# Vision tower: per-image recurrent mixer followed by top-2 routed expert MLPs

A Trainium2 kernel in raw Bass, and a series of changes to it. Each change is traced through the code, then its result is given.

Five engines run their own instruction streams, ordered by semaphores. A software-pipelined mixer phase moves each image through projection, normalisation, gated recurrence, routing and a shared MLP over successive `step` calls. An expert phase then walks routed rows in blocks of `BLK`, with each expert's block range read from `bounds`. TensorE multiplies F32R high and low parts, ScalarE applies the GELU, VectorE forms the low activations and gated results, and GPSIMD loads the next expert's weights, forms their low parts by subtraction and adds result rows into `out` by indirect DMA. On VectorE and GPSIMD, waits made through `dve_wait` or `pool_wait` with a register value are followed by a one-element write into a `carrier` tensor.

## The inputs

The reference program's inputs, by name, type and shape:

~~~text
x: float32 [16, 64, 256, 4]
cls_tok: float32 [1, 1, 256]
L0_tok_Wq_w: float32 [64, 64]
L0_tok_Wq_b: float32 [64]
L0_tok_Wk_w: float32 [64, 64]
L0_tok_Wk_b: float32 [64]
L0_tok_Wv_w: float32 [64, 64]
L0_tok_Wv_b: float32 [64]
L0_tok_w_bias: float32 [256, 256]
L0_tok_out_w: float32 [256, 256]
L0_tok_out_b: float32 [256]
L0_tok_ln_g: float32 [256]
L0_tok_ln_b: float32 [256]
L0_tok_local_mask: bool [256, 256]
L0_attn_W_in: float32 [256, 256]
L0_attn_b_in: float32 [256]
L0_attn_W_r: float32 [256, 256]
L0_attn_b_r: float32 [256]
L0_attn_W_i: float32 [256, 256]
L0_attn_b_i: float32 [256]
L0_attn_W_out: float32 [256, 256]
L0_attn_b_out: float32 [256]
L0_attn_log_a: float32 [256]
L0_ffn_Wfc_s: float32 [256, 1024]
L0_ffn_bfc_s: float32 [1024]
L0_ffn_Wproj_s: float32 [1024, 256]
L0_ffn_bproj_s: float32 [256]
L0_ffn_Wr: float32 [256, 8]
L0_ffn_Wfc: float32 [8, 256, 1024]
L0_ffn_bfc: float32 [8, 1024]
L0_ffn_Wproj: float32 [8, 1024, 256]
L0_ffn_bproj: float32 [8, 256]
~~~

## The kernel

This version passes the check below. Parts that the changes do not touch are left out, as marked.

~~~python
import concourse.bass as bass
from concourse import mybir
from contextlib import ExitStack
def vit_tower(nc, x, cls_tok, w_proj, bias_t, mask_t, out_w, ln_g, ln_b, w_in, w_r, w_i,
              w_out, b_in, b_r, b_i, b_out, log_a, w_route, fc_w, fc_b, pj_w, pj_b, out):
    F32, F32R, I32, U32, U8 = (mybir.dt.float32, mybir.dt.float32r, mybir.dt.int32,
                               mybir.dt.uint32, mybir.dt.uint8)
    ALU, ACT, AX = mybir.AluOpType, mybir.ActivationFunctionType, mybir.AxisListType
    P = 128
    NIMG, C, LH = x.shape
    H = w_proj.shape[1]
    L = LH // H
    D = C
    M = H * D
    LT, FT = L // P, M // P
    KA = C + 1
    NE = w_route.shape[1]
    HID = fc_w.shape[2]
    HT = HID // P
    BLK = L
    TOK = NIMG * L + 1
    SEQ = L + 1
    CLS_ROW = NIMG * SEQ
    TAIL_ROW = CLS_ROW + 1
    LIST_BLKS = (TOK + BLK - 1) // BLK + 1
    LIST = LIST_BLKS * BLK
    DUMP = NE * LIST
    SBLK = NIMG + 1
    MIN_BLKS = 2
    MAX_BLK = 2 * TOK // BLK + MIN_BLKS * NE
    FIRST_E, GATE_DIFF, GATE2, OUT_ROW = M, M + 1, M + 2, M + 3
    W = M + 4
    EPS = 1e-5
    BIG = 3e38
    v_rows = nc.dram_tensor("v_rows", (DUMP + 2 * P, W), F32, kind="Internal").ap()
    ctx = ExitStack()
    with ctx:
        memory = ctx
        def sb(name, shape, dt=F32):
            return memory.enter_context(nc.sbuf_tensor(name, shape, dt))
        def sem(name):
            return ctx.enter_context(nc.semaphore(name))
        def ps(name, shape):
            return ctx.enter_context(nc.psum_tensor(name, shape, F32))
        ident = sb("ident", [P, P])
        ones_pp = sb("ones_pp", [P, P])
        before = sb("before", [P, P])
        minus_half = sb("minus_half", [P, 2])
        eps = sb("eps", [P, 2])
        carrier = {k: sb(f"carrier_{k}", [1, 1]) for k in
                   ("dve", "end", "count", "pool", "start", "y", "set", "stage")}
        iota_i = sb("iota_i", [P, NE], I32)
        iota_m = sb("iota_m", [P, NE])
        list_i = sb("list_i", [P, NE], I32)
        list_f = sb("list_f", [P, NE])
        lines_i = sb("lines_i", [P, 3, 2], I32)
        lines_f = sb("lines_f", [P, 3, 2])
# ... lines 58 to 70 left out
        G_SLOTS = 4
        g_act = sb("g_act", [P, G_SLOTS, BLK])
        GH = sb("GH", [P, HT, BLK], F32R)
        GL = sb("GL", [P, HT, BLK], F32R)
        XH = [sb(f"xh{i}", [P, FT, BLK], F32R) for i in range(2)]
        XL = [sb(f"xl{i}", [P, FT, BLK], F32R) for i in range(2)]
# ... lines 77 to 93 left out
        slots = [sb(f"slots{i}", [P, 2, LT], U32) for i in range(2)]
        cnt_i = sb("cnt_i", [P, NE], I32)
        cnt_s = sb("cnt_s", [P, NE], I32)
        ends_i = sb("ends_i", [P, NE], I32)
        cnt = {k: sb(f"c_{k}", [P, NE]) for k in ("size", "n", "blocks", "end", "start", "skip")}
        bounds = sb("bounds", [P, NE + 1], I32)
        where = sb("where", [P, MAX_BLK + 1])
        hop = sb("hop", [P, NE, MAX_BLK + 1])
        where_i = sb("where_i", [P, MAX_BLK + 1], I32)
        CXH = sb("CXH", [P, FT, 2], F32R)
        CXL = sb("CXL", [P, FT, 2], F32R)
        c_h1 = sb("c_h1", [1, M])
        c_y = sb("c_y", [1, M])
# ... lines 107 to 127 left out
        X = [sb(f"x{i}", [KA, LH]) for i in range(2)]
        E = sb("E", [P, LT, 2 * M])
        tanh_q = sb("tanh_q", [P, LT, M])
        XR = [sb(f"xr{i}", [P, LT, M]) for i in range(2)]
        rden = sb("rden", [P, LT, M])
        Y = sb("Y", [P, LT, M])
        YT = sb("YT", [P, FT, L])
        H0 = [sb(f"h0_{i}", [P, LT, M]) for i in range(2)]
        H1 = [sb(f"h1_{i}", [P, LT, M]) for i in range(2)]
        U = sb("U", [P, LT, M])
        V = [sb(f"v{i}", [P, LT, W]) for i in range(2)]
        UTH = sb("UTH", [P, FT, L], F32R)
        UTL = sb("UTL", [P, FT, L], F32R)
        TR = sb("TR", [P, FT, L])
        TI = sb("TI", [P, FT, L])
        A = sb("A", [P, FT, L])
        S = sb("S", [P, FT, L])
        HS = sb("HS", [P, FT, L])
# ... lines 146 to 165 left out
        CV = sb("CV", [P, W])
# ... lines 167 to 169 left out
        R = sb("R", [P, 2, W])
# ... lines 171 to 237 left out
        DEPTH = 5
        PEEL = DEPTH + DEPTH % 2
# ... lines 240 to 249 left out
        def live(n):
            return not isinstance(n, int) or 0 <= n < NIMG
        def after(eng, semaphore, value):
            if not isinstance(value, int) or value > 0:
                eng.wait_ge(semaphore, value)
        def at_most(value, limit):
            return min(value, limit) if isinstance(value, int) else value
        CONSTS = 14
        CLS_MASK, CLS_ROUTE, ROUTE = 16, 28, 16
        def dve_wait(dve, semaphore, value, use="dve"):
            dve.wait_ge(semaphore, value)
            if not isinstance(value, int):
                dve.memset(carrier[use][:], 0.0)
        def pool_wait(pool, semaphore, value, use="pool"):
            pool.wait_ge(semaphore, value)
            if not isinstance(value, int):
                half = minus_half[0:1, 0:1]
                return pool.tensor_tensor(carrier[use][:], half, half, ALU.add)
        def flat(buf):
            return buf[:].rearrange("p a b -> p (a b)")
        def over_lt(a):
            return a[:].unsqueeze(1).to_broadcast([P, LT, a.shape[1]])
        def over_e(a):
            return a.unsqueeze(2).to_broadcast([P, LT, NE])
        W_LOADS = 5
        GATE_W = (w_r, w_i, w_in)
# ... lines 276 to 310 left out
            def step(t, par):
                if live(t) and not (isinstance(t, int) and t < 2):
                    load_x(t, par)
                if live(t - 5):
                    store_base(sp, t - 5)
            return step
        def experts_sync(sp):
# ... lines 318 to 339 left out
            with sp.Fori(1, end) as b:
                source = sp.value_load(where_i[0:1, bass.ds(b, 1)], min_val=0,
                                       max_val=NE * LIST_BLKS - 1)
                load_rows(b, source)
            sp.wait_ge(pt_ready, end)
            sp.wait_ge(info_read, end)
            sp.dma_start(R[:], rows(0)).then_inc(rows_loaded, 16)
            sp.wait_ge(added, end * 32 + 32)
            sp.wait_ge(rows_loaded, end * 16 + 16)
            sp.dma_start(c_y[:], out[CLS_ROW:CLS_ROW + 1, :]).then_inc(cls_out, 16)
            sp.wait_ge(cls_out, 16)
# ... lines 351 to 361 left out
        def pj_of(g):
            return expert_of(pj_w, g).rearrange("(j p) m -> p j m", p=P)
        def load_stage(pool, g):
            if not isinstance(g, int) or g > 0:
                pool_wait(pool, w_split, g, "stage")
            pool.dma_start(stage1[:], fc_of(g)).then_inc(staged, 16)
            pool.dma_start(stage2[:], pj_of(g)).then_inc(staged, 16)
        def load_high(pool, g, i):
            if not isinstance(g, int) or g > 1:
                pool_wait(pool, expert_done, g - 1, "set")
            pool.dma_start(W1H[i][:], fc_of(g)).then_inc(high_loaded, 16)
            pool.dma_start(W2H[i][:], pj_of(g)).then_inc(high_loaded, 16)
            pool.dma_start(fcb[i][:], expert_of(fc_b, g)).then_inc(biases_loaded[i], 16)
            pool.dma_start(pjb[i][:], expert_of(pj_b, g).to_broadcast([P, M])
                           ).then_inc(biases_loaded[i], 16)
        PARTS = 4
        def split_low(pool, g, i, part=None):
            if part in (None, 0):
                pool.wait_ge(staged, g * 32 + 32)
                pool.wait_ge(high_loaded, g * 32 + 32)
            for q in range(PARTS) if part is None else (part,):
                stage, high, low = ((stage1, W1H, W1L), (stage2, W2H, W2L))[q * 2 // PARTS]
                n = 2 * FT * HID // PARTS
                cols = slice((q % (PARTS // 2)) * n, (q % (PARTS // 2) + 1) * n)
                last = pool.tensor_tensor(flat(low[i])[:, cols], flat(stage)[:, cols],
                                          flat(high[i])[:, cols].bitcast(F32), ALU.subtract)
            if part in (None, PARTS - 1):
                last.then_inc(w_split, 1)
        def inv_std(pool, i, n):
            pool.wait_ge(mv_done[i], LT * (n + 1))
# ... lines 392 to 399 left out
        def mixer_pool(pool):
            pool.memset(minus_half[:], -0.5).then_inc(consts, 1)
            pool.memset(eps[:], EPS).then_inc(consts, 1)
            pool.memset(ones_pp[:], 1.0).then_inc(consts, 1)
            pool.memset(ident[:], 0.0).then_inc(consts, 1)
            pool.memset(zeros[:], 0.0).then_inc(consts, 1)
            pool.memset(tail_rows[:], 0.0).then_inc(consts, 1)
            pool.memset(CV[:], 0.0).then_inc(consts, 1)
            pool.wait_ge(consts, 7)
            pool.affine_select(out=ident[:], in_=ident[:], compare_op=ALU.not_equal, fill=1.0,
                               base=0, pattern=[[-1, P]], channel_multiplier=1).then_inc(consts, 1)
            pool.affine_select(out=before[:], in_=ones_pp[:], compare_op=ALU.is_gt, fill=0.0,
                               base=0, pattern=[[1, P]], channel_multiplier=-1).then_inc(consts, 1)
            pool.iota(iota_i[:], [[1, NE]], base=-NE, channel_multiplier=0).then_inc(consts, 1)
            pool.iota(list_i[:], [[LIST, NE]], base=0, channel_multiplier=0).then_inc(consts, 1)
            pool.iota(block_i[:], [[1, MAX_BLK + 1]], base=0, channel_multiplier=0
                      ).then_inc(consts, 1)
            pool.iota(lines_i[:, 0], [[P, 2]], base=DUMP, channel_multiplier=1)
            pool.iota(lines_i[:, 1], [[P, 2]], base=TAIL_ROW, channel_multiplier=1
                      ).then_inc(consts, 1)
            pool.iota(lines_i[:, 2], [[P, 2]], base=1, channel_multiplier=1).then_inc(consts, 1)
            pool.wait_ge(consts, CONSTS)
            for a in range(2):
                pool.dma_start(out[TAIL_ROW + a * P:TAIL_ROW + (a + 1) * P, :], zeros[:, a, :]
                               ).then_inc(added, 16)
            def cls_inv_std(i, count):
                pool.wait_ge(cls_dve, count)
                pool.tensor_tensor(c_ve[i][:, 0:1], c_mv[i][:, 1:2], eps[0:1, 0:1], ALU.add
                                   ).then_inc(cls_pool, 1)
# ... lines 429 to 436 left out
            for i in range(3):
                pool.tensor_tensor(gates_l[i][:], gates_raw[i], gates_h[i][:].bitcast(F32),
                                   ALU.subtract).then_inc(gate_w_split, 1)
            def step(t, par):
                if live(t - 3):
                    inv_std(pool, 2, t - 3)
                if live(t - 1):
                    n = t - 1
                    h0 = H0[1 - par]
                    inv_std(pool, 0, n)
                    if isinstance(n, int) and n == 0:
                        pool.wait_ge(w_loaded, 16 * W_LOADS)
                        pool.wait_ge(lnb_loaded, 16)
                    for i, (bc, semaphore, done) in enumerate((
                            (lng_bc, (hn_done, LT * (n + 1)), hg_done),
                            (lnb_bc, (hg_done, n + 1), h0_done))):
                        pool.wait_ge(*semaphore)
                        pool.tensor_tensor(h0[:], h0[:], over_lt(bc), (ALU.mult, ALU.add)[i]
                                           ).then_inc(done, 1)
                    inv_std(pool, 1, n)
                    pool.wait_ge(u_ready, LT * (n + 1))
                    pool.tensor_tensor(h0[:], h0[:], over_lt(bout_bc), ALU.add
                                       ).then_inc(h0b_done, 1)
                if isinstance(t, int) and t == 1:
                    cls_inv_std(1, 9)
                for g, part in {1: ((0, 0), (0, 1)), 2: ((0, 2),), 3: ((0, 3),),
                                4: ((1, 0), (1, 1)), 5: ((1, 2), (1, 3))
                                }.get(t if isinstance(t, int) else None, ()):
                    split_low(pool, g, g, part)
                if isinstance(t, int) and t == 3:
                    pool.wait_ge(seconds_stored, 16 * NE)
                    pool.wait_ge(cls_slots, 1)
                    for k in range(2):
                        scatter(pool, CV[:], slots[1][:, k, 0:1], cls_scattered)
                    load_high(pool, 1, 1)
                    load_stage(pool, 1)
                if live(t - 4):
                    n = t - 4
                    pool_wait(pool, slots_ready, n + 1)
                    for k in range(2):
                        for lt in range(LT):
                            scatter(pool, V[par][:, lt, :], slots[par][:, k, lt:lt + 1],
                                    scattered[par])
            return step
        def experts_pool(pool):
            load_stage(pool, 2)
            def add_rows(b):
                pool.wait_ge(carried, b * 2 + 1)
                pool_wait(pool, added, b * 32 + 32).then_inc(carried, 1)
                pool.wait_ge(carried, b * 2 + 2)
                pool_wait(pool, y_done, b * 2 + (2 * SBLK + 2), "y").then_inc(carried, 1)
                for a in range(2):
                    pool.indirect_dma_start(
                        out=out, out_offset=bass.IndirectOffsetOnAxis(ap=rows_to[:, a:a + 1],
                                                                      axis=0),
                        in_=yb[:, a, :], in_offset=None, compute_op=ALU.add).then_inc(added, 16)
            def expert(g, i, first, end, prefetch):
                if prefetch:
                    load_high(pool, g + 1, 1 - i)
                add_rows(first)
                if prefetch:
                    split_low(pool, g + 1, 1 - i)
                if prefetch == 2:
                    load_stage(pool, g + 2)
                with pool.Fori(first + 1, end) as b:
                    add_rows(b)
            def limits(g):
                first = pool.value_load(bounds[0:1, bass.ds(g - 1, 1)], min_val=0,
                                        max_val=MAX_BLK - MIN_BLKS)
                end = pool.value_load(bounds[0:1, bass.ds(g, 1)], min_val=MIN_BLKS,
                                      max_val=MAX_BLK)
                return first, end
            pool.wait_ge(bounds_ready, 1)
            pool.wait_ge(cls_stored, 16)
            pool.wait_ge(base_stored, 16 * NIMG)
            pool.tensor_tensor(carrier["start"][:], minus_half[0:1, 0:1], minus_half[0:1, 0:1],
                               ALU.add).then_inc(carried, 1)
            with pool.Fori(0, NE // 2 - 1) as pair:
                for i in (1, 0):
                    g = pair * 2 + (2 - i)
                    expert(g, i, *limits(g), 2)
            expert(NE - 1, 1, *limits(NE - 1), 1)
            expert(NE, 0, *limits(NE), 0)
        def split_product(pe, dst, w, cols, x, width=None):
            parts = [(a, b, k) for a, b in halves for k in range(FT)]
            for q, (a, b, k) in enumerate(parts):
                rhs = x[b][:, k, :] if width is None else x[b][:, k, 0:width]
                last = pe.matmul(dst, w[a][:, k, cols], rhs, start=(q == 0),
                                 stop=(q == len(parts) - 1))
            return last
        def fc(pe, b, i, j, xs, banks):
            if j >= len(banks):
                pe.wait_ge(gelu_done, b * HT + (j - len(banks) + 1))
            split_product(pe, banks[j % len(banks)], (W1H[i], W1L[i]), slice(j * P, (j + 1) * P), xs
                          ).then_inc(fc_ready, 1)
# ... lines 532 to 539 left out
        LAG = 3
        def mixer_tensor(pe):
# ... lines 542 to 548 left out
            def cls_a():
                pe.wait_ge(consts, CONSTS)
                pe.wait_ge(cls_dve, 3)
                columns(c_u, ps_ip[:, 0, :]).then_inc(cls_pe, 1)
                pe.wait_ge(gate_w_split, 6)
                pe.wait_ge(cls_dve, 4)
                for i in range(3):
                    for e in range(FT):
                        dst = ps_ri[:, i // 2, ((i % 2) * FT + e) * 2:((i % 2) * FT + e) * 2 + 2]
                        last = split_product(pe, dst, (gates_h[i], gates_l[i]),
                                             slice(e * P, (e + 1) * P), (c_uh, c_ul))
                last.then_inc(cls_pe, 1)
            def cls_b():
                pe.wait_ge(cls_dve, 7)
                pe.wait_ge(hx_done, 1)
                for k in range(FT):
                    last = pe.matmul(ps_h[0:1, 0, :], c_h[:, k:k + 1], wout_sb[:, k, :],
                                     start=(k == 0), stop=(k == FT - 1))
                last.then_inc(cls_pe, 1)
            def cls_c():
                pe.wait_ge(cls_dve, 10)
                pe.wait_ge(b_done, FT)
                columns(CV, ps_ip[:, 0, :]).then_inc(cls_pe, 1)
                pe.wait_ge(cls_dve, 11)
                pe.wait_ge(prep, 8)
                pe.wait_ge(tanh_done, FT)
                for q, (b, k) in enumerate([(b, k) for b in range(2) for k in range(FT)]):
                    last = pe.matmul(ps_lg[0:2, 0, :], (CXH, CXL)[b][:, k, :], route_hl[:, k, :],
                                     start=(q == 0), stop=(q == 2 * FT - 1))
                last.then_inc(cls_pe, 1)
            def cls_d():
                pe.wait_ge(route_dve, CLS_MASK)
                pe.wait_ge(tanh_done, 2 * FT)
                pe.matmul(ps_tot, ones_r[:], rmask[:, 0, :], start=True, stop=True
                          ).then_inc(cls_pe, 1)
            def head_view(par, lt, h):
                return X[par].rearrange("c (l h) -> c l h", h=H)[:, lt * P:(lt + 1) * P, h]
            def project(n, par, lt):
                pe.wait_ge(x_loaded[par], 8 * (n - par) + 16)
                after(pe, ekv_done, LT * n + lt)
                if lt == 0 and live(n - 5):
                    pe.wait_ge(gelu_done, HT * (n - 4))
                for h in range(H):
                    last = pe.matmul(ps_proj[:, h, :], head_view(par, lt, h), wproj[:, h, :],
                                     start=True, stop=True)
                last.then_inc(proj_ready, 1)
            def transposes(src):
                for lt in range(LT):
                    for f in range(FT):
                        last = pe.transpose(ps_t[:, f, lt * P:(lt + 1) * P],
                                            src[:, lt, f * P:(f + 1) * P], ident[:])
                return last
# ... lines 601 to 615 left out
            def input_gate(n, e):
# ... lines 617 to 620 left out
                split_product(pe, ps_ip[:, e, :], (gates_h[2], gates_l[2]),
                              slice(e * P, (e + 1) * P), (UTH, UTL)).then_inc(ip_ready, 1)
            def transpose_v(n, t, par):
                pe.wait_ge(v_ready, LT * (n + 1))
# ... lines 625 to 629 left out
            def transpose_u(n):
                pe.wait_ge(u_ready, LT * (n + 1))
                after(pe, vl_done, n - 1)
                transposes(U).then_inc(uT_ps, 1)
# ... lines 634 to 637 left out
                        pe.matmul(ps_rank[:, lt, :], (before_r if k == lt else ones_r)[:],
                                  rmask[:, k, :], start=(k == 0), stop=(k == lt))
                for k in range(LT):
                    last = pe.matmul(ps_tot, ones_r[:], rmask[:, k, :], start=(k == 0),
                                     stop=(k == LT - 1))
                last.then_inc(rank_ready, 1)
            pe.wait_ge(proj_loaded, 16)
            pe.wait_ge(ones_in_x, 2)
            def step(t, par):
                if live(t):
                    project(t, par, 0)
                if live(t - 1):
                    n = t - 1
                    if isinstance(n, int) and n == 0:
                        pe.wait_ge(consts, CONSTS)
                    pe.wait_ge(y_ready, n + 1)
                    after(pe, ul_done, n)
                    transposes(Y).then_inc(yT_ps, 1)
                if live(t - 4):
                    n = t - 4
                    pe.wait_ge(vl_done, n + 1)
# ... lines 659 to 670 left out
                    pe.wait_ge(hx_done, at_most(n + 2, NIMG))
                    for lt in range(LT):
                        for k in range(FT):
                            last = pe.matmul(ps_h[:, lt, :], HS[:, k, lt * P:(lt + 1) * P],
                                             wout_sb[:, k, :], start=(k == 0), stop=(k == FT - 1))
                    last.then_inc(attn_ready, 1)
                if live(t):
                    project(t, par, 1)
                if live(t - 1):
                    n = t - 1
                    if isinstance(n, int) and n == 0:
                        pe.wait_ge(w_loaded, 16 * W_LOADS)
                    pe.wait_ge(yT_sb, n + 1)
                    after(pe, h1_done, n - 1)
                    if isinstance(n, int) and n == 1:
# ... lines 686 to 705 left out
                for j in range(HT + LAG):
                    if j < HT and live(n):
                        if j == 0 and isinstance(n, int) and n == 0:
                            pe.wait_ge(w_split, 1)
                        if j == 0 and not live(t):
                            pe.wait_ge(gelu_done, HT * n)
                        fc(pe, n, 0, j, (XH[par], XL[par]), fc_loop)
                    if j == 1 and live(n):
# ... lines 714 to 724 left out
                        elif j == LAG:
                            after(pe, y_done, 2 * n)
                        project_hidden(pe, n, 0, j - LAG, y_loop)
                    if j == 5 and live(t - 2):
                        gate_pair(t - 2, 1)
                    if j == 6 and isinstance(t, int) and t == 1:
                        cls_a()
                    if j == 7 and live(t - 1):
                        transpose_u(t - 1)
                if isinstance(t, int) and t == 1:
                    cls_b()
                if isinstance(t, int) and t == 2:
                    cls_c()
                if isinstance(t, int) and t == 3:
                    cls_d()
            return step
        def experts_tensor(pe):
            def transpose_rows(b):
                pe.wait_ge(rows_loaded, b * 16 + 16)
# ... lines 744 to 748 left out
                last.then_inc(pt_ready, 1)
            def block(b, i, g):
                pe.wait_ge(w_split, g + 1)
                pe.wait_ge(xl_ready, b + 1)
                for j in range(HT):
                    fc(pe, b + SBLK, i, j, (XH[0], XL[0]), fc_after)
                    if j >= LAG:
                        if j == LAG:
                            pe.wait_ge(y_done, b * 2 + 2 * SBLK)
                        project_hidden(pe, b + SBLK, i, j - LAG, y_loop)
                transpose_rows(b + 1)
                for j in range(HT - LAG, HT):
                    project_hidden(pe, b + SBLK, i, j, y_loop)
            b = NIMG
            for j in range(HT):
                if j >= len(fc_loop):
                    pe.wait_ge(gelu_done, b * HT + (j - len(fc_loop) + 1))
                split_product(pe, fc_loop[j % 2][:, 0:2], (W1H[0], W1L[0]),
                              slice(j * P, (j + 1) * P), (CXH, CXL)).then_inc(fc_ready, 1)
            pe.wait_ge(vl_done, NIMG)
            transpose_rows(0)
# ... lines 770 to 777 left out
            experts(pe, block)
        def experts(eng, block, start=None, finish=None):
            eng.wait_ge(bounds_ready, 1)
            with eng.Fori(0, NE // 2) as pair:
                for i in (1, 0):
                    g = pair * 2 + (2 - i)
                    first = eng.value_load(bounds[0:1, bass.ds(g - 1, 1)], min_val=0,
                                           max_val=MAX_BLK - MIN_BLKS)
                    end = eng.value_load(bounds[0:1, bass.ds(g, 1)], min_val=MIN_BLKS,
                                         max_val=MAX_BLK)
                    if start:
                        start(g, i, pair + (1 - i))
                    with eng.Fori(first, end) as b:
                        block(b, i, g)
                    if finish:
                        finish(g, i)
        def gelu(act, b, i, j, banks, width=BLK):
            act.wait_ge(fc_ready, b * HT + (j + 1))
            if j >= G_SLOTS:
                act.wait_ge(gl_done, b * HT + (j - G_SLOTS + 1))
            act.activation(g_act[:, j % G_SLOTS, 0:width], banks[j % len(banks)][:, 0:width],
                           ACT.Gelu_apprx_tanh, bias=fcb[i][:, j:j + 1]).then_inc(gelu_done, 1)
        def mixer_scalar(act):
            def exp_and_tanh(n, par, lt):
                act.wait_ge(proj_ready, LT * n + lt + 1)
                after(act, nd_ready, LT * n)
                act.activation(E[:, lt, M:2 * M].rearrange("p (h d) -> p h d", h=H),
                               ps_proj[:, :, D:2 * D], ACT.Exp).then_inc(exp_done, 1)
                after(act, t1_done, LT * n)
                act.activation(tanh_q[:, lt, :].rearrange("p (h d) -> p h d", h=H),
                               ps_proj[:, :, 0:D], ACT.Tanh, scale=0.5)
                after(act, hx_done, n - 1)
                act.copy(XR[par][:, lt, :].rearrange("p (h d) -> p h d", h=H),
                         ps_proj[:, :, 3 * D:4 * D]).then_inc(tq_done, 1)
            def cls_a():
                act.wait_ge(cls_pe, 1)
                act.copy(c_uh[:].rearrange("p k c -> p (k c)"), ps_ip[:, 0, 0:2 * FT]
                         ).then_inc(cls_act, 1)
                act.wait_ge(cls_pe, 2)
                act.wait_ge(prep, 3)
                for i in range(2):
                    for e in range(FT):
                        c = (i * FT + e) * 2
                        last = act.activation(c_g[:, i, e:e + 1], ps_ri[:, 0, c:c + 1],
                                              ACT.Tanh, bias=bhalf[:, i, e:e + 1], scale=0.5)
                last.then_inc(cls_act, 1)
            def tanh_route(n):
                act.wait_ge(dif_done, n + 2)
                act.activation(rtanh[:], rdif[:], ACT.Tanh, scale=0.5).then_inc(route_act, 1)
            def high_g(n, j):
                act.wait_ge(gelu_done, n * HT + (j + 1))
                act.copy(GH[:, j, :], g_act[:, j % G_SLOTS, :]).then_inc(gh_done, 1)
            def tanh_gates(n, e):
                act.wait_ge(ri_ready, FT * n + e + 1)
                after(act, s_done, n)
                if isinstance(n, int) and n == 0:
                    act.wait_ge(gate_w_split, 6)
                act.activation(TR[:, e, :], ps_ri[:, 0, :], ACT.Tanh, bias=bhalf[:, 0, e:e + 1],
                               scale=0.5)
                act.activation(TI[:, e, :], ps_ri[:, 1, :], ACT.Tanh, bias=bhalf[:, 1, e:e + 1],
                               scale=0.5).then_inc(tanh_done, 1)
            def step(t, par):
                if live(t):
                    exp_and_tanh(t, par, 0)
                if live(t - 1):
                    act.wait_ge(yT_ps, t)
                    act.copy(YT[:], ps_t[:]).then_inc(yT_sb, 1)
                if isinstance(t, int) and t == 0:
                    act.wait_ge(prep, 2)
                    act.activation(ewT[:], ewT[:], ACT.Exp).then_inc(prep_act, 1)
                    act.wait_ge(prep, 4)
                    act.activation(a_exp[:, 0], a_clip[:, 0], ACT.Exp)
                    act.activation(a_exp[:, 1], a_clip[:, 1], ACT.Exp, scale=-1.0
                                   ).then_inc(prep_act, 1)
                if live(t):
                    exp_and_tanh(t, par, 1)
                if isinstance(t, int) and t == 0:
                    act.wait_ge(gate_w_loaded, 48)
                    for i in range(3):
                        act.copy(gates_h[i][:], gates_raw[i]).then_inc(gate_w_split, 1)
                if live(t - 4) and live(t):
                    tanh_route(t - 4)
                n = t - 4
                for j in range(HT + 1):
                    if live(n):
                        if isinstance(n, int) and n == 0 and j == 0:
                            act.wait_ge(biases_loaded[0], 32)
                        if j < HT:
                            gelu(act, n, 0, j, fc_loop)
                        if j == 0 and not live(t):
                            tanh_route(n)
                        if j:
                            high_g(n, j - 1)
                    if live(t - 3) and j == 5:
                        act.wait_ge(vT_ps, t - 2)
                        after(act, fc_ready, HT * (t - 4))
                        act.copy(XH[1 - par][:], ps_t[:]).then_inc(vh_done, 1)
                    if live(t - 2) and j in (3, 5):
                        tanh_gates(t - 2, j // 5)
                    if isinstance(t, int) and t == 1 and j == 6:
                        cls_a()
                    if live(t - 1) and j == 7:
                        act.wait_ge(uT_ps, t)
                        after(act, ip_ready, FT * (t - 1))
                        act.copy(UTH[:], ps_t[:]).then_inc(uh_done, 1)
                if isinstance(t, int) and t == 2:
                    act.wait_ge(cls_pe, 4)
                    act.copy(CXH[:].rearrange("p k c -> p (k c)"), ps_ip[:, 0, 0:2 * FT]
                             ).then_inc(cls_act, 1)
                    tanh_route(-1)
            return step
        def experts_scalar(act):
            for j in range(HT):
                gelu(act, NIMG, 0, j, fc_loop, 2)
            def high_x(b):
                act.wait_ge(pt_ready, b + 1)
                act.copy(XH[0][:], ps_t[:]).then_inc(xh_ready, 1)
            def start(g, i, nth):
                act.wait_ge(biases_loaded[i], nth * 32 + 32)
            def block(b, i, g):
                for j in range(HT):
                    gelu(act, b + SBLK, i, j, fc_after)
                high_x(b + 1)
            high_x(0)
            experts(act, block, start)
        def low_g(dve, b, j, width=BLK):
            dve.wait_ge(gh_done, b * HT + (j + 1))
            dve.tensor_tensor(GL[:, j, 0:width], g_act[:, j % G_SLOTS, 0:width],
                              GH[:, j, 0:width].bitcast(F32), ALU.subtract).then_inc(gl_done, 1)
        def mixer_vector(dve):
            def routed(n, instruction, k):
                instruction.then_inc(route_dve, 1)
                dve.wait_ge(route_dve, ROUTE * n + (CLS_ROUTE + k))
            def stats(i, srcs, n):
                for lt, src in enumerate(srcs):
                    dve.bn_stats(st[i][:, lt, :], src).then_inc(raw[i], 1)
                dve_wait(dve, raw[i], LT * (n + 1))
                for lt in range(LT):
                    dve.bn_aggr(mv[i][:, lt, :], st[i][:, lt, :]).then_inc(mv_done[i], 1)
# ... lines 917 to 946 left out
            def constants():
                dve.wait_ge(cls_pool, 2)
                dve.tensor_scalar(c_u[:], c_row[:], c_mv[0][:, 0:1], c_rs[0][:, 0:1],
                                  ALU.subtract, ALU.mult).then_inc(cls_dve, 1)
                dve.wait_ge(prep_act, 2)
                dve.tensor_tensor(a_den[:], a_exp[:, 0], a_exp[:, 1], ALU.add).then_inc(prep, 1)
# ... lines 953 to 961 left out
                dve.tensor_tensor(route_hl[:, :, NE:2 * NE], route_sb[:], route_h.bitcast(F32),
                                  ALU.subtract
                                  ).then_inc(prep, 1)
                dve.wait_ge(consts, CONSTS)
                dve.tensor_copy(iota_m[:], iota_i[:])
                dve.tensor_copy(ones_r[:], ones_pp[:])
# ... lines 968 to 999 left out
            def cls_b():
                dve.wait_ge(cls_pe, 3)
                dve.tensor_tensor(c_h1[:], c_row[:], ps_h[0:1, 0, :], ALU.add).then_inc(cls_row1, 1)
                dve.wait_ge(cls_row1, 1)
                dve.tensor_tensor(c_h1[:], c_h1[:], bout_bc[0:1, :], ALU.add).then_inc(cls_row1, 1)
# ... lines 1005 to 1009 left out
                dve.tensor_scalar(CV[0:1, 0:M], c_h1[:], c_mv[1][:, 0:1], c_rs[1][:, 0:1],
                                  ALU.subtract, ALU.mult).then_inc(cls_dve, 1)
            def cls_c():
                count = [0]
                def chain(instruction):
                    count[0] += 1
                    instruction.then_inc(route_dve, 1)
                    dve.wait_ge(route_dve, count[0])
                valid = ident[:, 0:1]
                dve.wait_ge(cls_act, 3)
# ... lines 1020 to 1049 left out
            def cls_d():
                dve.wait_ge(cls_pe, 6)
                dve.tensor_tensor(run[:], list_f[:], ps_tot, ALU.add).then_inc(run_ready, 1)
# ... lines 1053 to 1069 left out
            def step(t, par):
# ... lines 1071 to 1076 left out
                    def chain(instruction):
                        k[0] += 1
                        routed(n, instruction, k[0])
# ... lines 1080 to 1108 left out
                if live(t - 1):
# ... lines 1110 to 1112 left out
                    dve.tensor_tensor(h0[:], XR[1 - par][:], ps_h[:], ALU.add).then_inc(hx_done, 1)
                    dve_wait(dve, hx_done, n + 1)
                    stats(0, [h0[:, lt, :] for lt in range(LT)], n)
                if live(t):
# ... lines 1117 to 1163 left out
                if live(t - 1):
                    n = t - 1
                    dve_wait(dve, h0_done, n + 1)
                    stats(1, [H0[1 - par][:, lt, :] for lt in range(LT)], n)
                shared(t - 4, range(2, 3))
# ... lines 1169 to 1175 left out
                if live(t - 3):
                    n = t - 3
                    dve.wait_ge(vh_done, n + 1)
                    dve.tensor_tensor(XL[1 - par][:], ps_t[:], XH[1 - par][:].bitcast(F32),
                                      ALU.subtract).then_inc(vl_done, 1)
                if live(t - 2):
                    n = t - 2
# ... lines 1183 to 1239 left out
        def experts_vector(dve):
            count = [0]
            def chain(instruction):
                count[0] += 1
                instruction.then_inc(count_dve, 1)
                dve.wait_ge(count_dve, count[0])
            dve.wait_ge(run_ready, NIMG + 1)
            chain(dve.tensor_tensor(cnt["size"][:], run[:], list_f[:], ALU.subtract))
            chain(dve.tensor_scalar(cnt_i[:], cnt["size"][:], float(BLK - 1), None, ALU.add))
            chain(dve.tensor_scalar(cnt_s[:], cnt_i[:], BLK.bit_length() - 1, None,
                                    ALU.arith_shift_right))
            chain(dve.tensor_copy(cnt["n"][:], cnt_s[:]))
            chain(dve.tensor_scalar(cnt["blocks"][:], cnt["n"][:], float(MIN_BLKS), None, ALU.max))
            chain(dve.tensor_tensor_scan(cnt["end"][:], ones_pp[:, 0:NE], cnt["blocks"][:],
                                         0.0, ALU.mult, ALU.add))
            dve.memset(bounds[:, 0:1], 0)
            dve.tensor_copy(bounds[:, 1:NE + 1], cnt["end"][:]).then_inc(bounds_ready, 1)
            dve.tensor_scalar(cnt["skip"][:], cnt["blocks"][:], -1.0, float(LIST_BLKS),
                              ALU.mult, ALU.add)
            dve.tensor_copy(hop[:, NE - 1, :], block_f[:])
            chain(dve.memset(carrier["count"][:], 0.0))
            for e in range(NE - 1):
                last = dve.tensor_scalar(hop[:, e, :], block_f[:], cnt["end"][:, e:e + 1],
# ... lines 1263 to 1269 left out
            def next_x(b):
                dve.wait_ge(xh_ready, b + 1)
                dve.tensor_tensor(XL[0][:], ps_t[:], XH[0][:].bitcast(F32), ALU.subtract
                                  ).then_inc(xl_ready, 1)
            b = NIMG
            for j in range(HT):
                dve.wait_ge(gelu_done, b * HT + (j + 1))
                dve.tensor_copy(GH[:, j, 0:2], g_act[:, j % G_SLOTS, 0:2]).then_inc(gh_done, 1)
                low_g(dve, b, j, 2)
            next_info(0)
# ... lines 1280 to 1286 left out
            dve.tensor_tensor(c_y[:], c_y[:], c_h1[:], ALU.add).then_inc(cls_base, 1)
            dve.memset(carrier["end"][:], 0.0).then_inc(expert_done, 1)
            dve.wait_ge(base_stored, 16 * NIMG)
            def start(g, i, nth):
                dve_wait(dve, biases_loaded[i], nth * 32 + 32)
                dve_wait(dve, expert_done, g, "end")
            def block(b, i, g):
                for j in range(HT):
                    dve.wait_ge(gelu_done, (b + SBLK) * HT + (j + 1))
                    dve.tensor_copy(GH[:, j, :], g_act[:, j % G_SLOTS, :]).then_inc(gh_done, 1)
                    if j:
                        low_g(dve, b + SBLK, j - 1)
                    if j == 4:
                        dve.wait_ge(info_read, b + 1)
                        dve.tensor_scalar(info_t[:], info[:, :, 0], number[i][:], None,
                                          ALU.is_equal).then_inc(info_done, 1)
                    if j == 5:
                        dve.wait_ge(info_done, b * 4 + 1)
                        dve.tensor_tensor(info_t[:], info_t[:], info[:, :, 1], ALU.mult
                                          ).then_inc(info_done, 1)
                    if j == 6:
                        dve.wait_ge(info_done, b * 4 + 2)
                        dve.tensor_tensor(gate[:], info_t[:], info[:, :, 2], ALU.add
                                          ).then_inc(info_done, 1)
                low_g(dve, b + SBLK, HT - 1)
                next_x(b + 1)
                dve.wait_ge(added, b * 32 + 32)
                dve.tensor_copy(rows_to[:], info[:, :, 3]).then_inc(info_done, 1)
                dve.wait_ge(info_done, b * 4 + 4)
                next_info(b + 1)
                for a in range(2):
                    dve.wait_ge(y_ps, b * 2 + (2 * SBLK + a + 1))
                    dve.tensor_tensor(yt[:, a, :], y_loop[a], pjb[i][:], ALU.add
                                      ).then_inc(yt_done, 1)
                dve.wait_ge(yt_done, b * 2 + 2)
                for a in range(2):
                    dve.tensor_scalar(yb[:, a, :], yt[:, a, :], gate[:, a:a + 1], None, ALU.mult
                                      ).then_inc(y_done, 1)
            def finish(g, i):
                dve.tensor_scalar(number[i][:], number[i][:], 2.0, None, ALU.add
                                  ).then_inc(expert_done, 1)
            experts(dve, block, start, finish)
        block = ctx.enter_context(nc.Block())
        @block.sync
        def _(sp):
            steps(mixer_sync(sp))(sp)
            experts_sync(sp)
        @block.gpsimd
        def _(pool):
            steps(mixer_pool(pool))(pool)
            experts_pool(pool)
        @block.scalar
        def _(act):
            steps(mixer_scalar(act))(act)
            experts_scalar(act)
        @block.vector
        def _(dve):
            steps(mixer_vector(dve))(dve)
            experts_vector(dve)
        @block.tensor
        def _(pe):
            steps(mixer_tensor(pe))(pe)
            experts_tensor(pe)
def kernel(**inputs):
# ... lines 1351 to 1383 left out
    for name, a in list(arrays.items()):
        arrays[name] = a = np.ascontiguousarray(a)
        args.append(nc.dram_tensor(name, a.shape, my.dt.from_np(a.dtype), kind="ExternalInput").ap())
    rows = nimg * (length + 1)
    out = nc.dram_tensor("out", (rows + 1 + 256, m), my.dt.float32, kind="ExternalOutput").ap()
# ... lines 1389 to 1392 left out
~~~

## The check

Each version is built for the chip and then run in the instruction-level simulator with its race detector on. The run must end, and the outputs must be finite and agree with the reference within bounds. A version can fail by a data race (a PSUM bank conflict among them), a semaphore race, a deadlock, NaN or inf, wrong values, a read of memory that it has not written, or a refusal by the build. The simulator fills memory that was never written with NaN and refuses most reads of bytes that still belong to an earlier tile.

## Change 1, to the kernel above

~~~diff
--- before.py
+++ after.py
@@ -48,7 +48,7 @@
         minus_half = sb("minus_half", [P, 2])
         eps = sb("eps", [P, 2])
         carrier = {k: sb(f"carrier_{k}", [1, 1]) for k in
-                   ("dve", "end", "count", "pool", "start", "y", "set", "stage")}
+                   ("dve", "end", "count", "pool", "start", "y", "set", "stage", "w")}
         iota_i = sb("iota_i", [P, NE], I32)
         iota_m = sb("iota_m", [P, NE])
         list_i = sb("list_i", [P, NE], I32)
@@ -479,7 +479,6 @@
                                     scattered[par])
             return step
         def experts_pool(pool):
-            load_stage(pool, 2)
             def add_rows(b):
                 pool.wait_ge(carried, b * 2 + 1)
                 pool_wait(pool, added, b * 32 + 32).then_inc(carried, 1)
@@ -493,12 +492,9 @@
             def expert(g, i, first, end, prefetch):
                 if prefetch:
                     load_high(pool, g + 1, 1 - i)
-                add_rows(first)
-                if prefetch:
-                    split_low(pool, g + 1, 1 - i)
                 if prefetch == 2:
-                    load_stage(pool, g + 2)
-                with pool.Fori(first + 1, end) as b:
+                    load_stage(pool, g + 1)
+                with pool.Fori(first, end) as b:
                     add_rows(b)
             def limits(g):
                 first = pool.value_load(bounds[0:1, bass.ds(g - 1, 1)], min_val=0,
@@ -515,7 +511,7 @@
                 for i in (1, 0):
                     g = pair * 2 + (2 - i)
                     expert(g, i, *limits(g), 2)
-            expert(NE - 1, 1, *limits(NE - 1), 1)
+            expert(NE - 1, 1, *limits(NE - 1), 2)
             expert(NE, 0, *limits(NE), 0)
         def split_product(pe, dst, w, cols, x, width=None):
             parts = [(a, b, k) for a, b in halves for k in range(FT)]
@@ -797,6 +793,9 @@
                 act.wait_ge(gl_done, b * HT + (j - G_SLOTS + 1))
             act.activation(g_act[:, j % G_SLOTS, 0:width], banks[j % len(banks)][:, 0:width],
                            ACT.Gelu_apprx_tanh, bias=fcb[i][:, j:j + 1]).then_inc(gelu_done, 1)
+        def high_g(act, n, j):
+            act.wait_ge(gelu_done, n * HT + (j + 1))
+            act.copy(GH[:, j, :], g_act[:, j % G_SLOTS, :]).then_inc(gh_done, 1)
         def mixer_scalar(act):
             def exp_and_tanh(n, par, lt):
                 act.wait_ge(proj_ready, LT * n + lt + 1)
@@ -824,9 +823,6 @@
             def tanh_route(n):
                 act.wait_ge(dif_done, n + 2)
                 act.activation(rtanh[:], rdif[:], ACT.Tanh, scale=0.5).then_inc(route_act, 1)
-            def high_g(n, j):
-                act.wait_ge(gelu_done, n * HT + (j + 1))
-                act.copy(GH[:, j, :], g_act[:, j % G_SLOTS, :]).then_inc(gh_done, 1)
             def tanh_gates(n, e):
                 act.wait_ge(ri_ready, FT * n + e + 1)
                 after(act, s_done, n)
@@ -867,7 +863,7 @@
                         if j == 0 and not live(t):
                             tanh_route(n)
                         if j:
-                            high_g(n, j - 1)
+                            high_g(act, n, j - 1)
                     if live(t - 3) and j == 5:
                         act.wait_ge(vT_ps, t - 2)
                         after(act, fc_ready, HT * (t - 4))
@@ -897,6 +893,9 @@
             def block(b, i, g):
                 for j in range(HT):
                     gelu(act, b + SBLK, i, j, fc_after)
+                    if j:
+                        high_g(act, b + SBLK, j - 1)
+                high_g(act, b + SBLK, HT - 1)
                 high_x(b + 1)
             high_x(0)
             experts(act, block, start)
@@ -1290,12 +1289,22 @@
             def start(g, i, nth):
                 dve_wait(dve, biases_loaded[i], nth * 32 + 32)
                 dve_wait(dve, expert_done, g, "end")
-            def block(b, i, g):
+            def low_w(g, i, j):
+                stage, high, low = ((stage1, W1H, W1L), (stage2, W2H, W2L))[j * 2 // HT]
+                n = 2 * FT * HID // HT
+                cols = slice((j % (HT // 2)) * n, (j % (HT // 2) + 1) * n)
+                if j == 0:
+                    dve_wait(dve, staged, g * 32 + 32, "w")
+                    dve_wait(dve, high_loaded, g * 32 + 32, "w")
+                last = dve.tensor_tensor(flat(low[i])[:, cols], flat(stage)[:, cols],
+                                         flat(high[i])[:, cols].bitcast(F32), ALU.subtract)
+                if j == HT - 1:
+                    last.then_inc(w_split, 1)
+            def block(b, i, g, split=False):
                 for j in range(HT):
-                    dve.wait_ge(gelu_done, (b + SBLK) * HT + (j + 1))
-                    dve.tensor_copy(GH[:, j, :], g_act[:, j % G_SLOTS, :]).then_inc(gh_done, 1)
-                    if j:
-                        low_g(dve, b + SBLK, j - 1)
+                    low_g(dve, b + SBLK, j)
+                    if split:
+                        low_w(g + 1, 1 - i, j)
                     if j == 4:
                         dve.wait_ge(info_read, b + 1)
                         dve.tensor_scalar(info_t[:], info[:, :, 0], number[i][:], None,
@@ -1308,7 +1317,6 @@
                         dve.wait_ge(info_done, b * 4 + 2)
                         dve.tensor_tensor(gate[:], info_t[:], info[:, :, 2], ALU.add
                                           ).then_inc(info_done, 1)
-                low_g(dve, b + SBLK, HT - 1)
                 next_x(b + 1)
                 dve.wait_ge(added, b * 32 + 32)
                 dve.tensor_copy(rows_to[:], info[:, :, 3]).then_inc(info_done, 1)
@@ -1325,7 +1333,22 @@
             def finish(g, i):
                 dve.tensor_scalar(number[i][:], number[i][:], 2.0, None, ALU.add
                                   ).then_inc(expert_done, 1)
-            experts(dve, block, start, finish)
+            dve.wait_ge(bounds_ready, 1)
+            def expert(g, i, nth, split):
+                first = dve.value_load(bounds[0:1, bass.ds(g - 1, 1)], min_val=0,
+                                       max_val=MAX_BLK - MIN_BLKS)
+                end = dve.value_load(bounds[0:1, bass.ds(g, 1)], min_val=MIN_BLKS,
+                                     max_val=MAX_BLK)
+                start(g, i, nth)
+                with dve.Fori(first, end - 1) as b:
+                    block(b, i, g)
+                block(end - 1, i, g, split)
+                finish(g, i)
+            with dve.Fori(0, NE // 2 - 1) as pair:
+                for i in (1, 0):
+                    expert(pair * 2 + (2 - i), i, pair + (1 - i), True)
+            expert(NE - 1, 1, NE // 2 - 1, True)
+            expert(NE, 0, NE // 2, False)
         block = ctx.enter_context(nc.Block())
         @block.sync
         def _(sp):
~~~

The change moves the expert weights' low-part subtraction from GPSIMD's `split_low` to a VectorE `low_w` in the preceding expert's peeled last block, gives ScalarE the expert blocks' `GH` copies, and stages weights one expert ahead. Two things are to be checked: whether the two memsets of `carrier["w"]` in `low_w` are ordered against each other, and whether `end - 1` is a valid loop bound and block index wherever `block` uses it.

Inside `dve.Fori(0, NE // 2 - 1)` the expert number is a register expression, so `dve_wait` puts `dve.memset(carrier[use][:], 0.0)` behind each wait. `low_w` at `j == 0` calls it for `staged` and then for `high_loaded`, both with `"w"`. Only the wait on `high_loaded` stands between the two memsets. The DMAs that raise it were issued by `load_high` after `expert_done` reached g, which VectorE signals before expert g's first block. That wait therefore says nothing about the first memset.

Neighbouring places on VectorE's queue give the race detector no order; it wants a semaphore, as `chain` supplies elsewhere. The two writes to `carrier["w"]` are unordered in expert 1's last block. Both store 0.0, so a chip would end with the same bytes; only the check's rule is broken.

`cnt["blocks"]` is at least `MIN_BLKS` = 2, so `end - first` is at least 2. The loop to `end - 1` makes at least one trip and the peeled index `end - 1` is the expert's last block. The bound holds; the double memset does not.

Verdict: it fails with a data race.

Result: the version failed with a data race.

~~~text
RaceCondition: Single-core race (core 0)
WRITE(carrier_w) without proper synchronization with prior op WRITE(carrier_w) which is DVE instruction #1414, but this WRITE is only synchronized with DVE instructions through #1410.
Prior Instruction I-3478 : DVE Memset wait:S[staged]>=R[DVE_tmp_3475] out=[dt.float32@carrier_w_set:[[1, 1], [1, 1]]] mode=Const constant=0 
Current Instruction I-3480 : DVE Memset wait:S[high_loaded]>=R[DVE_tmp_3475] out=[dt.float32@carrier_w_set:[[1, 1], [1, 1]]] mode=Const constant=0 
~~~

## Change 2, to the kernel above

~~~diff
--- before.py
+++ after.py
@@ -493,12 +493,9 @@
             def expert(g, i, first, end, prefetch):
                 if prefetch:
                     load_high(pool, g + 1, 1 - i)
-                add_rows(first)
-                if prefetch:
-                    split_low(pool, g + 1, 1 - i)
                 if prefetch == 2:
-                    load_stage(pool, g + 2)
-                with pool.Fori(first + 1, end) as b:
+                    load_stage(pool, g + 1)
+                with pool.Fori(first, end) as b:
                     add_rows(b)
             def limits(g):
                 first = pool.value_load(bounds[0:1, bass.ds(g - 1, 1)], min_val=0,
@@ -1290,12 +1287,22 @@
             def start(g, i, nth):
                 dve_wait(dve, biases_loaded[i], nth * 32 + 32)
                 dve_wait(dve, expert_done, g, "end")
-            def block(b, i, g):
+            def low_w(g, i, j):
+                stage, high, low = ((stage1, W1H, W1L), (stage2, W2H, W2L))[j * 2 // HT]
+                n = 2 * FT * HID // HT
+                cols = slice((j % (HT // 2)) * n, (j % (HT // 2) + 1) * n)
+                if j == 0:
+                    dve_wait(dve, staged, g * 32 + 32, "w")
+                    dve_wait(dve, high_loaded, g * 32 + 32, "w")
+                last = dve.tensor_tensor(flat(low[i])[:, cols], flat(stage)[:, cols],
+                                         flat(high[i])[:, cols].bitcast(F32), ALU.subtract)
+                if j == HT - 1:
+                    last.then_inc(w_split, 1)
+            def block(b, i, g, split=False):
                 for j in range(HT):
-                    dve.wait_ge(gelu_done, (b + SBLK) * HT + (j + 1))
-                    dve.tensor_copy(GH[:, j, :], g_act[:, j % G_SLOTS, :]).then_inc(gh_done, 1)
-                    if j:
-                        low_g(dve, b + SBLK, j - 1)
+                    low_g(dve, b + SBLK, j)
+                    if split:
+                        low_w(g + 1, 1 - i, j)
                     if j == 4:
                         dve.wait_ge(info_read, b + 1)
                         dve.tensor_scalar(info_t[:], info[:, :, 0], number[i][:], None,
~~~

The change removes `split_low` from GPSIMD's `expert`, stages expert `g + 1` there, adds `low_w` and a `split` argument to VectorE's `block`, and drops that block's `GH` copies. Two things are to be checked: whether some engine still writes `GH` and increments `gh_done` in every expert block, and whether every expert's `W1L` and `W2L` are still written and `w_split` incremented before TensorE waits on it.

VectorE's `block` now opens with `low_g`, which waits for `gh_done`. The copies that raised it there are deleted, and `block` in `experts_scalar` issues only `gelu` and `high_x`. `experts` calls `block(b, i, g)`, so `split` stays False, `low_w` never runs and `w_split` stays at 2, while TensorE's `block` for expert 2 waits for 3. Both places would stall the run.

`experts_pool` still begins with `load_stage(pool, 2)`. Behind `w_split` ≥ 2 its DMA into `stage1` takes `staged` from 64 to 80. At pair 0, `g` is 1 and `load_stage(pool, g + 1)` loads expert 2 again behind the same, already met wait. GPSIMD's last wait on `staged` was `split_low`'s 64. The Trainium skill, "DMA: Bandwidth & Descriptors", says DMAs on one queue are not ordered in their writes, so two DMAs race on `stage1`.

Getting there needs `bounds_ready`, `cls_stored`, the stored base rows and `expert_done` ≥ 1. Ahead of its expert loop VectorE raises `bounds_ready`, completes the CLS row with `cls_base`, raises `expert_done` and itself waits for `base_stored`. No expert block need finish, so the race is met before the stalls.

Verdict: it fails with a data race.

Result: the version failed with a data race.

~~~text
RaceCondition: Single-core race (core 0)
WRITE(stage1) without proper synchronization with prior op WRITE(stage1) that updates staged to 80, but this WRITE only waited on staged >= 64. Both are SDMA packets (numbered per (queue, engine) ring, over the whole run, in the order their producers registered them): prior is packets on SWDGE queue 0 (qPoolDynamic) engines 0,1,2,3,4,5,6,7,8,9,10,11,12,13,14,15 (#80 on engine 0); current is packets on SWDGE queue 0 (qPoolDynamic) engines 0,1,2,3,4,5,6,7,8,9,10,11,12,13,14,15 (#86 on engine 0): same ring (engine 0), but no packet from #80 up to (not including) #86 carries DMB or WB, and a bit o [cut]
[cut]
~~~

## Change 3, to the kernel above

This one passes the check and is taken as given; a later change starts from it.

~~~diff
--- before.py
+++ after.py
@@ -48,7 +48,7 @@
         minus_half = sb("minus_half", [P, 2])
         eps = sb("eps", [P, 2])
         carrier = {k: sb(f"carrier_{k}", [1, 1]) for k in
-                   ("dve", "end", "count", "pool", "start", "y", "set", "stage")}
+                   ("dve", "end", "count", "pool", "start", "y", "set", "stage", "w", "wh")}
         iota_i = sb("iota_i", [P, NE], I32)
         iota_m = sb("iota_m", [P, NE])
         list_i = sb("list_i", [P, NE], I32)
@@ -97,6 +97,7 @@
         ends_i = sb("ends_i", [P, NE], I32)
         cnt = {k: sb(f"c_{k}", [P, NE]) for k in ("size", "n", "blocks", "end", "start", "skip")}
         bounds = sb("bounds", [P, NE + 1], I32)
+        lasts = sb("lasts", [P, NE + 1], I32)
         where = sb("where", [P, MAX_BLK + 1])
         hop = sb("hop", [P, NE, MAX_BLK + 1])
         where_i = sb("where_i", [P, MAX_BLK + 1], I32)
~~~

## Change 4, on top of change 3

~~~diff
--- before.py
+++ after.py
@@ -480,7 +480,6 @@
                                     scattered[par])
             return step
         def experts_pool(pool):
-            load_stage(pool, 2)
             def add_rows(b):
                 pool.wait_ge(carried, b * 2 + 1)
                 pool_wait(pool, added, b * 32 + 32).then_inc(carried, 1)
@@ -494,12 +493,9 @@
             def expert(g, i, first, end, prefetch):
                 if prefetch:
                     load_high(pool, g + 1, 1 - i)
-                add_rows(first)
-                if prefetch:
-                    split_low(pool, g + 1, 1 - i)
                 if prefetch == 2:
-                    load_stage(pool, g + 2)
-                with pool.Fori(first + 1, end) as b:
+                    load_stage(pool, g + 1)
+                with pool.Fori(first, end) as b:
                     add_rows(b)
             def limits(g):
                 first = pool.value_load(bounds[0:1, bass.ds(g - 1, 1)], min_val=0,
@@ -516,7 +512,7 @@
                 for i in (1, 0):
                     g = pair * 2 + (2 - i)
                     expert(g, i, *limits(g), 2)
-            expert(NE - 1, 1, *limits(NE - 1), 1)
+            expert(NE - 1, 1, *limits(NE - 1), 2)
             expert(NE, 0, *limits(NE), 0)
         def split_product(pe, dst, w, cols, x, width=None):
             parts = [(a, b, k) for a, b in halves for k in range(FT)]
@@ -798,6 +794,9 @@
                 act.wait_ge(gl_done, b * HT + (j - G_SLOTS + 1))
             act.activation(g_act[:, j % G_SLOTS, 0:width], banks[j % len(banks)][:, 0:width],
                            ACT.Gelu_apprx_tanh, bias=fcb[i][:, j:j + 1]).then_inc(gelu_done, 1)
+        def high_g(act, n, j):
+            act.wait_ge(gelu_done, n * HT + (j + 1))
+            act.copy(GH[:, j, :], g_act[:, j % G_SLOTS, :]).then_inc(gh_done, 1)
         def mixer_scalar(act):
             def exp_and_tanh(n, par, lt):
                 act.wait_ge(proj_ready, LT * n + lt + 1)
@@ -825,9 +824,6 @@
             def tanh_route(n):
                 act.wait_ge(dif_done, n + 2)
                 act.activation(rtanh[:], rdif[:], ACT.Tanh, scale=0.5).then_inc(route_act, 1)
-            def high_g(n, j):
-                act.wait_ge(gelu_done, n * HT + (j + 1))
-                act.copy(GH[:, j, :], g_act[:, j % G_SLOTS, :]).then_inc(gh_done, 1)
             def tanh_gates(n, e):
                 act.wait_ge(ri_ready, FT * n + e + 1)
                 after(act, s_done, n)
@@ -868,7 +864,7 @@
                         if j == 0 and not live(t):
                             tanh_route(n)
                         if j:
-                            high_g(n, j - 1)
+                            high_g(act, n, j - 1)
                     if live(t - 3) and j == 5:
                         act.wait_ge(vT_ps, t - 2)
                         after(act, fc_ready, HT * (t - 4))
@@ -898,6 +894,9 @@
             def block(b, i, g):
                 for j in range(HT):
                     gelu(act, b + SBLK, i, j, fc_after)
+                    if j:
+                        high_g(act, b + SBLK, j - 1)
+                high_g(act, b + SBLK, HT - 1)
                 high_x(b + 1)
             high_x(0)
             experts(act, block, start)
@@ -1254,6 +1253,8 @@
             chain(dve.tensor_tensor_scan(cnt["end"][:], ones_pp[:, 0:NE], cnt["blocks"][:],
                                          0.0, ALU.mult, ALU.add))
             dve.memset(bounds[:, 0:1], 0)
+            dve.memset(lasts[:, 0:1], 0)
+            chain(dve.tensor_scalar(lasts[:, 1:NE + 1], cnt["end"][:], -1.0, None, ALU.add))
             dve.tensor_copy(bounds[:, 1:NE + 1], cnt["end"][:]).then_inc(bounds_ready, 1)
             dve.tensor_scalar(cnt["skip"][:], cnt["blocks"][:], -1.0, float(LIST_BLKS),
                               ALU.mult, ALU.add)
@@ -1291,12 +1292,22 @@
             def start(g, i, nth):
                 dve_wait(dve, biases_loaded[i], nth * 32 + 32)
                 dve_wait(dve, expert_done, g, "end")
-            def block(b, i, g):
+            def low_w(g, i, j):
+                stage, high, low = ((stage1, W1H, W1L), (stage2, W2H, W2L))[j * 2 // HT]
+                n = 2 * FT * HID // HT
+                cols = slice((j % (HT // 2)) * n, (j % (HT // 2) + 1) * n)
+                if j == 0:
+                    dve_wait(dve, staged, g * 32 + 32, "w")
+                    dve_wait(dve, high_loaded, g * 32 + 32, "wh")
+                last = dve.tensor_tensor(flat(low[i])[:, cols], flat(stage)[:, cols],
+                                         flat(high[i])[:, cols].bitcast(F32), ALU.subtract)
+                if j == HT - 1:
+                    last.then_inc(w_split, 1)
+            def block(b, i, g, split=False):
                 for j in range(HT):
-                    dve.wait_ge(gelu_done, (b + SBLK) * HT + (j + 1))
-                    dve.tensor_copy(GH[:, j, :], g_act[:, j % G_SLOTS, :]).then_inc(gh_done, 1)
-                    if j:
-                        low_g(dve, b + SBLK, j - 1)
+                    low_g(dve, b + SBLK, j)
+                    if split:
+                        low_w(g + 1, 1 - i, j)
                     if j == 4:
                         dve.wait_ge(info_read, b + 1)
                         dve.tensor_scalar(info_t[:], info[:, :, 0], number[i][:], None,
@@ -1309,7 +1320,6 @@
                         dve.wait_ge(info_done, b * 4 + 2)
                         dve.tensor_tensor(gate[:], info_t[:], info[:, :, 2], ALU.add
                                           ).then_inc(info_done, 1)
-                low_g(dve, b + SBLK, HT - 1)
                 next_x(b + 1)
                 dve.wait_ge(added, b * 32 + 32)
                 dve.tensor_copy(rows_to[:], info[:, :, 3]).then_inc(info_done, 1)
@@ -1326,7 +1336,22 @@
             def finish(g, i):
                 dve.tensor_scalar(number[i][:], number[i][:], 2.0, None, ALU.add
                                   ).then_inc(expert_done, 1)
-            experts(dve, block, start, finish)
+            dve.wait_ge(bounds_ready, 1)
+            def expert(g, i, nth, split):
+                first = dve.value_load(bounds[0:1, bass.ds(g - 1, 1)], min_val=0,
+                                       max_val=MAX_BLK - MIN_BLKS)
+                last = dve.value_load(lasts[0:1, bass.ds(g, 1)], min_val=MIN_BLKS - 1,
+                                      max_val=MAX_BLK - 1)
+                start(g, i, nth)
+                with dve.Fori(first, last) as b:
+                    block(b, i, g)
+                block(last, i, g, split)
+                finish(g, i)
+            with dve.Fori(0, NE // 2 - 1) as pair:
+                for i in (1, 0):
+                    expert(pair * 2 + (2 - i), i, pair + (1 - i), True)
+            expert(NE - 1, 1, NE // 2 - 1, True)
+            expert(NE, 0, NE // 2, False)
         block = ctx.enter_context(nc.Block())
         @block.sync
         def _(sp):
~~~

The change moves the expert weights' low-part subtraction to VectorE's `low_w` in a peeled last block indexed from `lasts`, gives ScalarE the expert blocks' `GH` copies, and stages weights one expert ahead. Two things are to be checked: whether ScalarE overwrites `GH` only after TensorE has finished the previous block's reads, and whether the waits on `w_split`, `staged`, `high_loaded` and `expert_done` between GPSIMD and VectorE can always be met.

TensorE's `block` issues every `fc` and `project_hidden` of one block before `fc` of the next. ScalarE's `high_g` for column j - 1 follows `gelu` of j, which waits for that block's `fc_ready`. The Trainium skill, "TensorE: Matmul & The Clock Gate", says matmuls complete in program order, so the previous block's reads of `GH` are over. `gelu` of j needs `gl_done` only for j - 4, whose `high_g` was issued right after `gelu` of j - 3; no circle forms.

The mixer leaves `w_split` at 2. For g = 1 to NE - 1 GPSIMD, behind the `add_rows` of earlier experts, waits for `expert_done` ≥ g and `w_split` ≥ g + 1; none of these needs a block of expert g. It then brings `staged` and `high_loaded` to 32g + 64, exactly what `low_w(g + 1, ...)` awaits. Expert NE - 1 has prefetch 2, so the last stage is loaded too.

`low_w` raises `w_split` to g + 2 in expert g's last block; TensorE asks for that at expert g + 1. That block's `next_x` needs `transpose_rows(b + 1)`, issued inside block b. `"w"` and `"wh"` are separate carriers, and `lasts` holds `end` - 1, so each block runs once.

Verdict: it passes the check.

Result: the version passed the check.

## Change 5, on top of change 4

~~~diff
--- before.py
+++ after.py
@@ -638,15 +638,22 @@
                     last = pe.matmul(ps_tot, ones_r[:], rmask[:, k, :], start=(k == 0),
                                      stop=(k == LT - 1))
                 last.then_inc(rank_ready, 1)
+            def spare(count, bank):
+                for _ in range(count):
+                    pe.matmul(bank, ones_pp[:], ones_pp[:], start=True, stop=True)
+            pe.wait_ge(consts, CONSTS)
+            spare(9, ps_h[:, 0, 0:P])
             pe.wait_ge(proj_loaded, 16)
             pe.wait_ge(ones_in_x, 2)
             def step(t, par):
+                if isinstance(t, int) and t == 2:
+                    spare(7, ps_ip[:, 0, 0:P])
                 if live(t):
                     project(t, par, 0)
+                if isinstance(t, int) and t < 2:
+                    spare(3, ps_h[:, 0, 0:P])
                 if live(t - 1):
                     n = t - 1
-                    if isinstance(n, int) and n == 0:
-                        pe.wait_ge(consts, CONSTS)
                     pe.wait_ge(y_ready, n + 1)
                     after(pe, ul_done, n)
                     transposes(Y).then_inc(yT_ps, 1)
@@ -671,8 +678,12 @@
                             last = pe.matmul(ps_h[:, lt, :], HS[:, k, lt * P:(lt + 1) * P],
                                              wout_sb[:, k, :], start=(k == 0), stop=(k == FT - 1))
                     last.then_inc(attn_ready, 1)
+                if isinstance(t, int) and t == 1:
+                    spare(3, ps_h[:, 0, 0:P])
                 if live(t):
                     project(t, par, 1)
+                if isinstance(t, int) and t == 0:
+                    spare(3, ps_h[:, 0, 0:P])
                 if live(t - 1):
                     n = t - 1
                     if isinstance(n, int) and n == 0:
@@ -725,12 +736,17 @@
                     if j == 5 and live(t - 2):
                         gate_pair(t - 2, 1)
                     if j == 6 and isinstance(t, int) and t == 1:
+                        spare(7, ps_ri[:, 1, 0:P])
                         cls_a()
+                    if j == 7 and isinstance(t, int) and t in (2, 3):
+                        spare(5, ps_proj[:, 0, 0:P])
                     if j == 7 and live(t - 1):
                         transpose_u(t - 1)
                 if isinstance(t, int) and t == 1:
+                    spare(5, ps_ri[:, 0, P:2 * P])
                     cls_b()
                 if isinstance(t, int) and t == 2:
+                    spare(9, ps_proj[:, 0, 0:P])
                     cls_c()
                 if isinstance(t, int) and t == 3:
                     cls_d()
~~~

The change adds `spare` matmuls of `ones_pp`, whose results are unused, at points of TensorE's early steps, targeting `ps_h`, `ps_ip`, `ps_ri` and `ps_proj`, and moves the `consts` wait ahead of the steps. Two things are to be checked: whether all reads of `project`'s output in `ps_proj` have finished before a `spare` overwrites it, and whether the `spare` writes to `ps_ri` are ordered against other engines' accesses to it.

The first `spare` into `ps_proj` stands at `t` = 2, `j == 7`, and the batch of nine at the end of that step. All of them are behind step 1 on TensorE's queue, so step 1's writes to `ps_ri` come before the check first.

In step 1 `cls_a` ends with the gate products into `ps_ri` and raises `cls_pe` to 2. Only then does ScalarE's `cls_a` read `ps_ri[:, 0, c:c + 1]` for its Tanh. TensorE goes on to `transpose_u(0)`, which waits on VectorE's `u_ready`, and then issues `spare(5, ps_ri[:, 0, P:2 * P])`. The wait `pe.wait_ge(cls_dve, 7)` in `cls_b` stands behind that spare. No wait shown between `cls_a` and that spare is on ScalarE's Tanh, so ScalarE's reads and these five writes are unordered.

The Tanh reads columns below 4 * FT and the spare fills 128 to 255, but `tanh_gates` reads rows of `ps_ri` that are `L` wide, and `L` is 256 because `step` projects `lt` 0 and 1; two rows of 256 fp32 are 2,048 bytes, one bank. The Trainium skill, "PSUM — Partial Sum Buffer", says two engines on one bank and quadrant collide even at disjoint columns and that colliding reads return wrong data. On a chip the Tanh could therefore read wrong data as well.

Verdict: it fails with a data race.

Result: the version failed with a data race.

~~~text
PsumBankConflict: PSUM bank conflict (core 0): Activation READ(ps_ri) and the earlier PE WRITE(ps_ri) both use PSUM bank 6, partitions 0-31, and nothing orders them: the earlier instruction is PE instruction #109 and engine Activation is only synchronized with PE instructions through #100. Two engines may not access one 2048-byte PSUM bank within the same 32-partition quadrant at the same time, reads included and whether or not their bytes overlap (here partitions 0-127 on PE and 0-127 on Activation): the bank is one single-ported RAM per partition and the hardware does not arbitrate. On trn2 the NEFF runs to completion and NRT reports TRAINIUM_NC_ERROR_TYPE_PSUM_COLLISION (NRT_EXEC_COMPLETED_WITH_ERR, code 1004), a colliding read can return corrupted data and a colliding Activation or DVE write is mostly dropped; measured for every pairing of a PE write, an Activation read or write and a DVE read or write in one block, clean across quadrants and across banks. Order the two with a semaphore wait, or put them on different banks. (neuron-cc's scheduler fences such pairs, in a pass concourse does not run; Tile serializes the accesses to each PSUM bank.)
[cut]
~~~

## Change 6, on top of change 4

~~~diff
--- before.py
+++ after.py
@@ -638,15 +638,22 @@
                     last = pe.matmul(ps_tot, ones_r[:], rmask[:, k, :], start=(k == 0),
                                      stop=(k == LT - 1))
                 last.then_inc(rank_ready, 1)
+            def spare(count, bank):
+                for _ in range(count):
+                    pe.matmul(bank, ones_pp[:], ones_pp[:], start=True, stop=True)
+            pe.wait_ge(consts, CONSTS)
+            spare(9, ps_h[:, 0, 0:P])
             pe.wait_ge(proj_loaded, 16)
             pe.wait_ge(ones_in_x, 2)
             def step(t, par):
+                if isinstance(t, int) and t == 2:
+                    spare(7, ps_ip[:, 0, 0:P])
                 if live(t):
                     project(t, par, 0)
+                if isinstance(t, int) and t < 2:
+                    spare(3, ps_h[:, 0, 0:P])
                 if live(t - 1):
                     n = t - 1
-                    if isinstance(n, int) and n == 0:
-                        pe.wait_ge(consts, CONSTS)
                     pe.wait_ge(y_ready, n + 1)
                     after(pe, ul_done, n)
                     transposes(Y).then_inc(yT_ps, 1)
@@ -671,8 +678,12 @@
                             last = pe.matmul(ps_h[:, lt, :], HS[:, k, lt * P:(lt + 1) * P],
                                              wout_sb[:, k, :], start=(k == 0), stop=(k == FT - 1))
                     last.then_inc(attn_ready, 1)
+                if isinstance(t, int) and t == 1:
+                    spare(3, ps_h[:, 0, 0:P])
                 if live(t):
                     project(t, par, 1)
+                if isinstance(t, int) and t == 0:
+                    spare(3, ps_h[:, 0, 0:P])
                 if live(t - 1):
                     n = t - 1
                     if isinstance(n, int) and n == 0:
~~~

The change adds `spare` matmuls of `ones_pp`, whose results are unused, into `ps_h` before and during steps 0 and 1 and into `ps_ip` at step 2, and moves TensorE's `consts` wait ahead of the steps. Two things are to be checked: whether every earlier read of `ps_ip` has finished before step 2's `spare`, and whether no `ps_h` value still to be read is overwritten by a `spare`.

Before step 2, `cls_a` fills `ps_ip` through `columns(c_u, ps_ip[:, 0, :])`, and ScalarE copies 2 * FT of those columns to `c_uh`. TensorE's gate products take `(c_uh, c_ul)` behind `pe.wait_ge(cls_dve, 4)`, the wait by which the version it starts from has both halves complete. `cls_b` further waits for `cls_dve` ≥ 7. Both stand ahead of `spare(7, ps_ip[:, 0, 0:P])` on TensorE's queue. An image's gates belong to `t - 2`, so image 0's come behind the spare, in step 2. The earlier reads of `ps_ip` are finished.

`ps_h` takes nine spares before the steps, then six in step 0 and six in step 1, the last three ahead of `project(1, par, 1)`. Image 0's product from `YT` can only follow `pe.wait_ge(yT_sb, n + 1)`, which stands after that projection. `cls_b` writes `ps_h` later still, with `start=(k == 0)`. PSUM writes land in issue order, so no awaited value is overwritten.

GPSIMD raises `consts` to 14 waiting only on its own first seven, so the moved wait is met and still precedes `transposes(Y)`.

Verdict: it passes the check.

Result: the version passed the check.
